# A change to a kernel

A Trainium2 kernel in Tile. Each change is traced through the code before it is run; then its result is given, and at the end why.

## The inputs

From the reference program:

~~~python
kernel_name = 'mk_pixart_seq_d2_seqx_r4_3214d6'
~~~

The reference program's inputs, by name, type and shape:

~~~text
x: float32 [32, 128, 256]
cond_1024: float32 [32, 256]
ctx_1024: float32 [32, 128, 256]
mask_BxS2_bf0: bool [32, 128]
L0_xcond_ada_w: float32 [256, 1536]
L0_xcond_ada_b: float32 [1536]
L0_xcond_qkv_w: float32 [256, 768]
L0_xcond_qkv_b: float32 [768]
L0_xcond_sa_proj_w: float32 [256, 256]
L0_xcond_sa_proj_b: float32 [256]
L0_xcond_q_w: float32 [256, 256]
L0_xcond_q_b: float32 [256]
L0_xcond_kv_w: float32 [256, 512]
L0_xcond_kv_b: float32 [512]
L0_xcond_ca_proj_w: float32 [256, 256]
L0_xcond_ca_proj_b: float32 [256]
L0_xcond_fc1_w: float32 [256, 1024]
L0_xcond_fc1_b: float32 [1024]
L0_xcond_fc2_w: float32 [1024, 256]
L0_xcond_fc2_b: float32 [256]
L1_xcond_ln1_w: float32 [512, 256]
L1_xcond_ln1_b: float32 [512]
L1_xcond_ln2_w: float32 [512, 256]
L1_xcond_ln2_b: float32 [512]
L1_xcond_ln3_w: float32 [512, 256]
L1_xcond_ln3_b: float32 [512]
L1_xcond_qkv_w: float32 [768, 256]
L1_xcond_sa_out_w: float32 [256, 256]
L1_xcond_q_w: float32 [256, 256]
L1_xcond_k_w: float32 [256, 256]
L1_xcond_v_w: float32 [256, 256]
L1_xcond_ca_out_w: float32 [256, 256]
L1_xcond_ffn_w1: float32 [1024, 256]
L1_xcond_ffn_b1: float32 [1024]
L1_xcond_ffn_w2: float32 [256, 1024]
L1_xcond_ffn_b2: float32 [256]
~~~

## The kernel

This version passes the check below. Lines that stand in the diff are not repeated here, as marked.

~~~python
from contextlib import ExitStack
import numpy as np
import concourse.bass as bass
import concourse.tile as tile
from concourse import mybir
from concourse._compat import with_exitstack
from concourse.masks import make_identity
F32 = mybir.dt.float32
U8 = mybir.dt.uint8
AF = mybir.ActivationFunctionType
ALU = mybir.AluOpType
AX = mybir.AxisListType
PSUM = bass.MemoryType.PSUM
P = 128
B, S, D, H, HD, DF = 32, 128, 256, 16, 16, 1024
KC = D // P
FC = DF // P
GB = 4
GT = GB * S
# ... lines 20 to 30 stand in the diff
    def pool(name, bufs, **kw):
# ... lines 32 to 39 stand in the diff
    ident = const.tile([P, P], F32, name="ident")
# ... lines 41 to 54 stand in the diff
        n = v.shape[0] // P
        t = const.tile([P, n], F32, name=f"c_{name}")
        with nc.allow_non_contiguous_dma(reason="short bias vectors, once"):
            nc.sync.dma_start(out=t, in_=v.rearrange("(c p) -> p c", p=P))
        return t
    mods = {}
    gates = {}
    with tc.tile_pool(name="prep", bufs=1) as prep:
        cond = prep.tile([B, D], F32, name="cond")
        nc.sync.dma_start(out=cond, in_=a["cond_1024"])
        ada = prep.tile([P, KC, 6 * D], F32, name="ada")
        nc.sync.dma_start(out=ada, in_=a["L0_xcond_ada_w"].rearrange("(c p) n -> p c n", p=P))
        lnw = []
        for i in (1, 2, 3):
            t = prep.tile([P, KC, 2 * D], F32, name=f"lnw{i}")
            nc.scalar.dma_start(out=t, in_=a[f"L1_xcond_ln{i}_w"].rearrange("(c p) n -> p c n", p=P))
            lnw.append(t)
        ada_bc = load_cols("L0_xcond_ada_b")
        ln_bc = [load_cols(f"L1_xcond_ln{i}_b") for i in (1, 2, 3)]
        silu = prep.tile([B, D], F32, name="silu")
        nc.scalar.activation(silu, cond, AF.Silu)
        embT = {}
        for name, src in (("raw", cond), ("silu", silu)):
            ps = mm([P, KC, B], f"ps_emb_{name}")
            for c in range(KC):
                nc.tensor.transpose(ps[:, c, :], src[:, c * P:(c + 1) * P], ident[:B, :B])
            t = prep.tile([P, KC, B], F32, name=f"embT_{name}")
            nc.vector.tensor_copy(t, ps)
            embT[name] = t
        def modulation(name, w, emb, bias, col, one):
            ps = mm([P, KC, B], f"ps_mod_{name}")
            t = const.tile([P, KC, B], F32, name=f"mod_{name}")
            for c in range(KC):
                at = col + c * P
                for k in range(KC):
                    nc.tensor.matmul(
                        ps[:, c, :], lhsT=w[:, k, at:at + P], rhs=embT[emb][:, k, :],
                        start=(k == 0), stop=(k == KC - 1),
                    )
            for c in range(KC):
                b = bias[:, col // P + c:col // P + c + 1]
                nc.vector.tensor_scalar(t[:, c, :], ps[:, c, :], b, 1.0 if one else 0.0, ALU.add, ALU.add)
            return t
        for name, at in (("sa", 0), ("ff", 3)):
            mods["L0", name] = (
                modulation(f"{name}_scale", ada, "silu", ada_bc, (at + 1) * D, True),
                modulation(f"{name}_shift", ada, "silu", ada_bc, at * D, False),
            )
        for i in (1, 2, 3):
            mods["L1", i] = (
                modulation(f"ln{i}_gamma", lnw[i - 1], "raw", ln_bc[i - 1], 0, True),
                modulation(f"ln{i}_beta", lnw[i - 1], "raw", ln_bc[i - 1], D, False),
            )
        ada_b = a["L0_xcond_ada_b"]
        for name, at in (("sa", 2 * D), ("ff", 5 * D)):
            gbias = prep.tile([B, D], F32, name=f"gbias_{name}")
            nc.sync.dma_start(out=gbias, in_=ada_b[at:at + D].partition_broadcast(B))
            ps = mm([B, D], f"ps_gate_{name}")
            for k in range(KC):
                nc.tensor.matmul(ps, lhsT=embT["silu"][:, k, :], rhs=ada[:, k, at:at + D],
                                 start=(k == 0), stop=(k == KC - 1))
            t = prep.tile([B, D], F32, name=f"gate_{name}")
            nc.vector.tensor_tensor(t, ps, gbias, ALU.add)
# ... lines 118 to 144 stand in the diff
    w_q = load_weight("L0_xcond_q_w", D, D)
    w_kv = load_weight("L0_xcond_kv_w", D, 2 * D)
# ... lines 147 to 154 stand in the diff
    c_qkv = load_cols("L0_xcond_qkv_b")
    c_q = load_cols("L0_xcond_q_b")
# ... lines 157 to 441 stand in the diff
    nc = bacc.Bacc("TRN2", target_bir_lowering=False, num_devices=1)
    arrays, args = {}, {}
    for name, v in {**inputs, **_constants()}.items():
# ... lines 445 to 455 stand in the diff
~~~

## The check

Each version is built for the chip and then run in the instruction-level simulator with its race detector on. The run must end, and the outputs must be finite and agree with the reference within bounds. A version can fail by a data race, a semaphore race, a deadlock, NaN or inf, wrong values, a read of memory that it has not written, or a refusal by the build. The simulator fills memory that was never written with NaN and refuses most reads of bytes that still belong to an earlier tile. Tile gives a tile its slot at its first write; tiles of one tag take their slots in the order in which the code first writes them, while other ready work may be reordered; a deadlock over slots is found when the kernel is built.

## Change 1, to the kernel above

~~~diff
--- before.py
+++ after.py
@@ -20,11 +20,66 @@
 NG = B // GB
 SCALE = HD ** -0.5
 BIG = 3.0e38
-LEAD = 10
+NS = 2
+R, C = 4, 4
+TOP, MASK = 1, 9
+class Clock:
+    HOP, TABLE, PACE = 0.15, 1.3, 1.25
+    def __init__(self):
+        self.free = dict.fromkeys(("pe", "dve", "act", "pool", "sp"), 0.0)
+        self.slots = {"sc": [0.0], "at": [0.0, 0.0], "mm": [0.0, 0.0]}
+        self.table = None
+    def run(self, engine, ready, took):
+        if engine == "pe":
+            took *= self.PACE
+        end = max(ready + self.HOP, self.free[engine]) + took
+        self.free[engine] = end
+        return end
+    def act(self, ready, took, table=None):
+        if table and table != self.table:
+            took += self.TABLE
+            self.table = table
+        return self.run("act", ready, took)
+    def dma(self, ready, took=2.3):
+        self.free["sp"] = max(ready + self.HOP, self.free["sp"]) + 0.06
+        return self.free["sp"] + took
+    def slot(self, kind):
+        return min(self.slots[kind]) if kind else 0.0
+    def hold(self, kind, until):
+        at = self.slots[kind]
+        at[at.index(min(at))] = until
+class Tasks:
+    def __init__(self, clock):
+        self.clock = clock
+        self.waiting = []
+    def spawn(self, gen):
+        self.step([gen, None])
+    def step(self, task):
+        task[1] = next(task[0], None)
+        if task[1] is not None:
+            self.waiting.append(task)
+    def run(self):
+        while self.waiting:
+            def start(task):
+                ready, kind, _ = task[1]
+                return max(ready() if callable(ready) else ready, self.clock.slot(kind))
+            now = self.clock.free["pe"] + 0.05
+            task = min(self.waiting, key=lambda t: (0, t[1][2], start(t)) if start(t) <= now else (1, start(t), 0))
+            self.waiting.remove(task)
+            self.step(task)
 class Stream:
-    def __init__(self, pool, i):
-        self.one = pool(f"one{i}", 1)
-        self.x = pool(f"x{i}", 2)
+    def __init__(self, pool, const, i):
+        self.y = pool(f"y{i}", 2)
+        self.h = pool(f"h{i}", 3)
+        self.q = const.tile([P, C, GT], F32, name=f"queries{i}")
+        self.k = const.tile([P, C, GT], F32, name=f"keys{i}")
+        self.v = const.tile([P, GB, D, 2], F32, name=f"values{i}")
+        self.xt = const.tile([P, KC, GT], F32, name=f"xt{i}")
+        self.cxt = const.tile([P, KC, GT], F32, name=f"cxt{i}")
+    def pair(self, name):
+        return self.y.tile([P, 2, D], F32, tag="y", name=name)
+    def half(self, shape, name):
+        return self.h.tile(shape, F32, tag="h", name=name)
 @with_exitstack
 def two_blocks(ctx: ExitStack, tc: tile.TileContext, a: dict, out: bass.AP):
     nc = tc.nc
@@ -32,8 +87,9 @@
         return ctx.enter_context(tc.tile_pool(name=name, bufs=bufs, **kw))
     const = pool("const", 1)
     dram = pool("dram", 1, space=bass.MemoryType.DRAM)
-    ps_sc = pool("ps_sc", 2, space=PSUM)
-    ps_pt = pool("ps_pt", 2, space=PSUM)
+    dram2 = pool("dram2", 4, space=bass.MemoryType.DRAM)
+    ps_sc = pool("ps_sc", 1, space=PSUM)
+    ps_at = pool("ps_at", 2, space=PSUM)
     ps_mm = pool("ps_mm", 2, space=PSUM)
     def mm(shape, name):
         return ps_mm.tile(shape, F32, tag="mm", name=name)
@@ -41,14 +97,15 @@
     make_identity(nc, ident)
     neg_half = const.tile([P, GB], F32, name="neg_half")
     nc.gpsimd.memset(neg_half, -0.5)
+    tops = []
+    for i in range(2):
+        t = const.tile([P, R, P // R], F32, name=f"tops{i}")
+        nc.gpsimd.memset(t, 0.0)
+        tops.append(t)
     later = []
     def load_weight(name, rows, cols):
         t = const.tile([P, rows // P, cols], F32, name=f"w_{name}")
         later.append((t, a[name].rearrange("(c p) n -> p c n", p=P)))
-        return t
-    def load_rows(name, src, n):
-        t = const.tile([P, n], F32, name=f"r_{name}")
-        nc.sync.dma_start(out=t, in_=src.partition_broadcast(P))
         return t
     def load_cols(name):
         v = a[name]
@@ -118,27 +175,16 @@
             g = dram.tile([B, D], F32, name=f"gate_dram_{name}")
             nc.sync.dma_start(out=g, in_=t)
             gates[name] = g
-        padded = {}
-        raw = {}
-        for name, cols in (("qkv_w", 3 * D), ("q_w", D), ("k_w", D)):
-            if name == "qkv_w":
-                w1 = const.tile([P, KC, D], F32, name="w_L1_v1")
-                raw[name] = prep.tile([P, KC, 2 * D], F32, name="raw_qk")
-                src = a["L1_xcond_qkv_w"].rearrange("(c p) n -> p c n", p=P)
-                nc.scalar.dma_start(out=raw[name], in_=src[:, :, 0:2 * D])
-                nc.scalar.dma_start(out=w1, in_=src[:, :, 2 * D:3 * D])
-            else:
-                raw[name] = prep.tile([P, KC, D], F32, name=f"raw_{name}")
-                nc.scalar.dma_start(
-                    out=raw[name], in_=a[f"L1_xcond_{name}"].rearrange("(c p) n -> p c n", p=P))
-        for name, src, at in (("q1", "qkv_w", 0), ("k1", "qkv_w", D), ("q2", "q_w", 0), ("k2", "k_w", 0)):
-            t = const.tile([P, KC, H, 2 * HD], F32, name=f"pad_{name}")
-            for k in range(KC):
-                w = raw[src][:, k, at:at + D].rearrange("p (h d) -> p h d", d=HD)
-                nc.gpsimd.tensor_copy(t[:, k, :, 0:16], w)
-                nc.gpsimd.tensor_copy(t[:, k, :, 16:24], w[:, :, 8:16])
-                nc.gpsimd.tensor_copy(t[:, k, :, 24:32], w[:, :, 0:8])
-            padded[name] = t.rearrange("p k h d -> p k (h d)")
+        m8 = prep.tile([B, S], U8, name="m8")
+        nc.sync.dma_start(out=m8, in_=a["mask_BxS2_bf0"])
+        mf = prep.tile([B, S], F32, name="mf")
+        nc.vector.tensor_scalar(mf, m8, -BIG, None, ALU.mult)
+        masks = dram.tile([B, S], F32, name="mask_dram")
+        nc.sync.dma_start(out=masks, in_=mf)
+        zf = prep.tile([B, S], F32, name="zf")
+        nc.gpsimd.memset(zf, 0.0)
+        zeros = dram.tile([B, S], F32, name="zero_dram")
+        nc.sync.dma_start(out=zeros, in_=zf)
     w_qkv = const.tile([P, KC, 3 * D], F32, name="w_qkv")
     nc.sync.dma_start(out=w_qkv, in_=a["L0_xcond_qkv_w"].rearrange("(c p) n -> p c n", p=P))
     w_sa = load_weight("L0_xcond_sa_proj_w", D, D)
@@ -147,8 +193,11 @@
     w_ca = load_weight("L0_xcond_ca_proj_w", D, D)
     w_fc1 = load_weight("L0_xcond_fc1_w", D, DF)
     w_fc2 = load_weight("L0_xcond_fc2_w", DF, D)
+    w1_qkv = load_weight("L1_xcond_qkv_w", D, 3 * D)
     w1_sa = load_weight("L1_xcond_sa_out_w", D, D)
-    w1_v2 = load_weight("L1_xcond_v_w", D, D)
+    w1_q = load_weight("L1_xcond_q_w", D, D)
+    w1_k = load_weight("L1_xcond_k_w", D, D)
+    w1_v = load_weight("L1_xcond_v_w", D, D)
     w1_ca = load_weight("L1_xcond_ca_out_w", D, D)
     w1_f1 = load_weight("L1_xcond_ffn_w1", D, DF)
     w1_f2 = load_weight("L1_xcond_ffn_w2", DF, D)
@@ -157,285 +206,399 @@
     c_kv = load_cols("L0_xcond_kv_b")
     c_fc1 = load_cols("L0_xcond_fc1_b")
     c_f1 = load_cols("L1_xcond_ffn_b1")
-    r_v = load_rows("v", a["L0_xcond_qkv_b"][2 * D:3 * D], D)
+    def load_rows(name, src, n):
+        t = const.tile([P, n], F32, name=f"r_{name}")
+        nc.sync.dma_start(out=t, in_=src.partition_broadcast(P))
+        return t
     r_sa = load_rows("sa", a["L0_xcond_sa_proj_b"], D)
-    r_vc = load_rows("vc", a["L0_xcond_kv_b"][D:2 * D], D)
     r_ca = load_rows("ca", a["L0_xcond_ca_proj_b"], D)
     r_fc2 = load_rows("fc2", a["L0_xcond_fc2_b"], D)
     r_f2 = load_rows("f2", a["L1_xcond_ffn_b2"], D)
-    rope = const.tile([P, S], F32, name="rope")
+    rope = const.tile([P, 2, 2, S], F32, name="rope")
     nc.sync.dma_start(out=rope, in_=a["rope"])
-    fold = const.tile([P, P], F32, name="fold")
-    nc.sync.dma_start(out=fold, in_=a["fold"])
-    parity = const.tile([P, 2], F32, name="parity")
-    nc.sync.dma_start(out=parity, in_=a["parity"])
-    p_p = pool("p_p", 3)
+    rows = const.tile([P, C + 1], F32, name="rows")
+    nc.sync.dma_start(out=rows, in_=a["rows"])
+    streams = [Stream(pool, const, i) for i in range(NS)]
+    xs = pool("xs", NS + 1)
+    p_p = pool("p_p", 4)
+    p_a = pool("p_a", 2)
     p_s = pool("p_s", 4)
-    streams = [Stream(pool, i) for i in range(2)]
-    def bcast(v, n):
-        return v.unsqueeze(1).to_broadcast([P, n, v.shape[1]])
-    def normed_T(wm, x, eps, mod, g, name):
-        mv = p_s.tile([P, GB, 2], F32, tag="mv", name=f"mv_{name}")
-        for b in range(GB):
-            st = p_s.tile([P, 6], F32, tag="st", name=f"st_{name}_{b}")
-            nc.vector.bn_stats(st, x[:, b, :])
+    for i, wm in enumerate(streams):
+        eng = nc.vector if i == 0 else nc.gpsimd
+        for c in range(C):
+            eng.tensor_copy(wm.q[:, c, :], rows[:, C:C + 1].to_broadcast([P, GT]))
+            eng.tensor_copy(wm.k[:, c, :], rows[:, c:c + 1].to_broadcast([P, GT]))
+        eng.memset(wm.v, 1.0)
+    clock = Clock()
+    tasks = Tasks(clock)
+    def with_values(name, row, bias, w):
+        wide = p_a.tile([P, KC, P], F32, tag="qa", name=f"wide_{name}")
+        ps = mm([P, D], f"ps_bias_{name}")
+        for k in range(KC):
+            nc.vector.tensor_copy(wide[:, k, :], bias[:, k:k + 1].to_broadcast([P, P]))
+            nc.tensor.matmul(ps, lhsT=wide[:, k, :], rhs=w[:, k, :], start=(k == 0), stop=(k == KC - 1))
+        nc.vector.tensor_tensor(row, row, ps, ALU.add)
+    def normed_T(wm, x, p, ready, eps, mod, g, name):
+        mv = p_s.tile([P, 2, 2], F32, tag="mv", name=f"mv_{name}_{p}")
+        yield ready, None, 0
+        for b in range(2):
+            st = p_s.tile([P, 6], F32, tag="st", name=f"st_{name}_{p}_{b}")
+            nc.vector.bn_stats(st, x[:, 2 * p + b, :])
             nc.vector.bn_aggr(mv[:, b, :], st)
-        ve = p_s.tile([P, GB], F32, tag="ve", name=f"ve_{name}")
+        t = clock.run("dve", ready, 1.2)
+        ve = p_s.tile([P, 2], F32, tag="ve", name=f"ve_{name}_{p}")
         nc.gpsimd.tensor_scalar(ve, mv[:, :, 1], eps, None, ALU.add)
-        rstd = p_s.tile([P, GB], F32, tag="rstd", name=f"rstd_{name}")
-        nc.gpsimd.tensor_tensor(rstd, ve, neg_half, ALU.pow)
-        xn = wm.one.tile([P, GB, D], F32, tag="y", name=f"xn_{name}")
-        for b in range(GB):
-            nc.vector.tensor_scalar(xn[:, b, :], x[:, b, :], mv[:, b, 0:1], rstd[:, b:b + 1],
+        rstd = p_s.tile([P, 2], F32, tag="rstd", name=f"rstd_{name}_{p}")
+        nc.gpsimd.tensor_tensor(rstd, ve, neg_half[:, 0:2], ALU.pow)
+        t = clock.run("pool", t, 1.3)
+        yield t, None, 0
+        xn = wm.pair(f"xn_{name}_{p}")
+        for b in range(2):
+            nc.vector.tensor_scalar(xn[:, b, :], x[:, 2 * p + b, :], mv[:, b, 0:1], rstd[:, b:b + 1],
                                     ALU.subtract, ALU.mult)
-        yield
-        xt = wm.one.tile([P, KC, GT], F32, tag="xt", name=f"xt_{name}")
+        t = clock.run("dve", t, 1.0)
+        return (yield from transposed(wm.xt, xn, p, t, mod, g, f"{name}_{p}"))
+    def transposed(to, xn, p, t, mod, g, name):
+        yield t, "mm", 1
+        ps = mm([P, KC, 2, S], f"ps_xt_{name}")
         for c in range(KC):
-            ps = mm([P, GT], f"ps_xt_{name}_{c}")
-            for b in range(GB):
-                nc.tensor.transpose(ps[:, b * S:(b + 1) * S], xn[:, b, c * P:(c + 1) * P], ident)
-            if mod is None:
-                nc.vector.tensor_copy(xt[:, c, :], ps)
-                continue
+            for b in range(2):
+                nc.tensor.transpose(ps[:, c, b, :], xn[:, b, c * P:(c + 1) * P], ident)
+        t = clock.run("pe", t, 0.44)
+        cut = slice(2 * p * S, (2 * p + 2) * S)
+        if mod is None:
+            nc.scalar.copy(to[:, :, cut].rearrange("p c (b s) -> p c b s", s=S), ps)
+            t = clock.act(t, 0.6)
+        else:
             scale, shift = mod
-            for b in range(GB):
-                at = g * GB + b
-                cut = slice(b * S, (b + 1) * S)
-                if b % 2:
-                    nc.scalar.activation(xt[:, c, cut], ps[:, cut], AF.Identity,
-                                         bias=shift[:, c, at:at + 1], scale=scale[:, c, at:at + 1])
-                else:
-                    nc.vector.tensor_scalar(xt[:, c, cut], ps[:, cut], scale[:, c, at:at + 1],
-                                            shift[:, c, at:at + 1], ALU.mult, ALU.add)
-            yield
-        return xt
-    def rows_T(w, col, src, name):
-        ps = mm([P, GT], f"ps_{name}")
+            ends = []
+            for b in range(2):
+                for c in range(KC):
+                    at = g * GB + 2 * p + b
+                    one = to[:, c, (2 * p + b) * S:(2 * p + b + 1) * S]
+                    if c:
+                        nc.scalar.activation(one, ps[:, c, b, :], AF.Identity,
+                                             bias=shift[:, c, at:at + 1], scale=scale[:, c, at:at + 1])
+                        ends.append(clock.act(t, 0.45))
+                    else:
+                        nc.vector.tensor_scalar(one, ps[:, c, b, :], scale[:, c, at:at + 1],
+                                                shift[:, c, at:at + 1], ALU.mult, ALU.add)
+                        ends.append(clock.run("dve", t, 0.41))
+            t = max(ends)
+        clock.hold("mm", t)
+        return t
+    def rows_T(w, col, src, name, cut=slice(0, GT)):
+        ps = mm([P, cut.stop - cut.start], f"ps_{name}")
         for k in range(KC):
-            nc.tensor.matmul(ps, lhsT=w[:, k, col:col + P], rhs=src[:, k, :],
+            nc.tensor.matmul(ps, lhsT=w[:, k, col:col + P], rhs=src[:, k, cut],
                              start=(k == 0), stop=(k == KC - 1))
         return ps
-    def values(wm, w, col, src, bias, name):
-        v = wm.one.tile([P, GB, H, HD + 1], F32, tag="v", name=f"v_{name}")
-        nc.gpsimd.memset(v[:, :, :, HD:HD + 1], 1.0)
-        for b2 in range(0, GB, 2):
-            ps = mm([P, 2, D], f"ps_v_{name}_{b2}")
+    def values(wm, w, col, src, t, name):
+        for p in range(2):
+            yield t, "mm", 3
+            ps = mm([P, 2 * D], f"ps_v_{name}_{p}")
             for b in range(2):
                 for k in range(KC):
-                    nc.tensor.matmul(ps[:, b, :], lhsT=src[:, k, (b2 + b) * S:(b2 + b + 1) * S],
+                    nc.tensor.matmul(ps[:, b * D:(b + 1) * D], lhsT=src[:, k, (2 * p + b) * S:(2 * p + b + 1) * S],
                                      rhs=w[:, k, col:col + D], start=(k == 0), stop=(k == KC - 1))
+            end = clock.run("pe", t, 1.72)
+            nc.scalar.copy(wm.v[:, 2 * p:2 * p + 2, :, 0], ps.rearrange("p (b d) -> p b d", d=D))
+            end = clock.act(end, 0.6)
+            clock.hold("mm", end)
+        return end
+    def plain(to, wm, w, col, src, t, bias, name):
+        st = wm.half([P, KC, GT], f"st_{name}")
+        for c in range(KC):
+            yield t, "mm", 3
+            ps = rows_T(w, col + c * P, src, f"{name}_{c}")
+            end = clock.run("pe", t, 1.72)
+            at = col // P + c
+            nc.scalar.activation(st[:, c, :], ps, AF.Identity, bias=bias[:, at:at + 1])
+            end = clock.act(end, 0.69)
+            clock.hold("mm", end)
+            for e in range(2):
+                nc.sync.dma_start(out=to[0:P:2, 2 * c + e, :], in_=st[64 * e:64 * e + 64, c, :])
+                there = clock.dma(end)
+        return there
+    def turned(to, wm, w, col, src, t, name):
+        st = []
+        for e in range(2):
+            yield t, "mm", 3
+            ps = rows_T(w, col + e * P, src, f"{name}_{e}")
+            end = clock.run("pe", t, 1.72)
+            st.append(wm.half([P, 2, GT], f"st_{name}_{e}"))
+            nc.vector.tensor_tensor(
+                st[e].rearrange("p t (b s) -> p t b s", s=S),
+                ps.rearrange("p (b s) -> p b s", s=S).unsqueeze(1).to_broadcast([P, 2, GB, S]),
+                rope[:, e].unsqueeze(2).to_broadcast([P, 2, GB, S]), ALU.mult)
+            end = clock.run("dve", end, 1.22)
+            clock.hold("mm", end)
+        for e in range(2):
+            nc.gpsimd.tensor_tensor(st[0][:, e, :], st[0][:, e, :], st[1][:, e, :], ALU.add)
+            end = clock.run("pool", end, 1.27)
+            for c in range(C):
+                nc.sync.dma_start(out=to[2 * e:P:4, c, :], in_=st[0][32 * c:32 * c + 32, e, :])
+                there = clock.dma(end)
+        return there
+    count = [0]
+    def attention(wm, masked, t, name, done):
+        q, k, v = wm.q, wm.k, wm.v
+        ou, qa, pt = {}, {}, {}
+        t_top, t_qa, t_pt = {}, {}, {}
+        def group_rows(b, lhs, rhs, what):
+            sc = ps_sc.tile([P, R, C * S], F32, tag="sc", name=f"{what}_{name}_{b}")
+            for c in range(C):
+                for r in range(R):
+                    nc.tensor.matmul(sc[:, r, c * S:(c + 1) * S], lhsT=lhs(slice(32 * r, 32 * r + 32), c),
+                                     rhs=rhs(slice(32 * r, 32 * r + 32), c), start=True, stop=True)
+            return sc
+        top = {}
+        def maxima(b):
+            cut = slice(b * S, (b + 1) * S)
+            sc = group_rows(b, lambda p, c: q[p, c, cut], lambda p, c: k[p, c, cut], "s")
+            end = clock.run("pe", t, 0.9)
+            top[b] = tops[count[0] % len(tops)]
+            count[0] += 1
+            for r in range(0, R, 2):
+                nc.vector.tensor_reduce(top[b][:, r:r + 2, TOP:TOP + 2 * C:2],
+                                        sc[:, r:r + 2, :].rearrange("p r (c s) -> p r c s", s=S), AX.X, ALU.max)
+            if masked:
+                cols = top[b][:, :, TOP:TOP + 2 * C:2]
+                nc.vector.tensor_scalar(cols, cols, 2.0, 0.5, ALU.mult, ALU.mult)
+            t_top[b] = clock.run("dve", end, 2.55)
+            clock.hold("sc", t_top[b])
+        def queries(b):
+            cut = slice(b * S, (b + 1) * S)
+            ps = ps_at.tile([P, S], F32, tag="at", name=f"topT_{name}_{b}")
+            nc.tensor.transpose(ps, top[b].rearrange("p r i -> p (r i)"), ident)
+            end = clock.run("pe", t_top[b], 0.11)
+            qa[b] = p_a.tile([P, C, S], F32, tag="qa", name=f"qa_{name}_{b}")
+            nc.vector.tensor_tensor(qa[b], q[:, :, cut], ps.unsqueeze(1).to_broadcast([P, C, S]), ALU.subtract)
+            t_qa[b] = clock.run("dve", end, 0.69)
+            clock.hold("at", t_qa[b])
+        def exponentials(b):
+            cut = slice(b * S, (b + 1) * S)
+            sc = group_rows(b, lambda p, c: k[p, c, cut], lambda p, c: qa[b][p, c, :], "t")
+            end = clock.run("pe", t_qa[b], 0.9)
+            pt[b] = []
+            for r in range(0, R, 2):
+                e = p_p.tile([P, 2, C * S], F32, tag="pt", name=f"pt_{name}_{b}_{r}")
+                nc.scalar.activation(e, sc[:, r:r + 2, :], AF.Exp, scale=SCALE)
+                pt[b].append(e)
+            t_pt[b] = clock.act(end, 2.15, "exp")
+            clock.hold("sc", t_pt[b])
+        def products(b):
+            cut = slice(b % 2 * S, (b % 2 + 1) * S)
+            if b % 2 == 0:
+                ou[b // 2] = wm.half([P, C, 2 * S], f"ou_{name}_{b // 2}")
+            av = ps_at.tile([P, C * S], F32, tag="at", name=f"av_{name}_{b}")
+            for c in range(C):
+                for r in range(R):
+                    at = (R * c + r) * HD
+                    lhs = v[:, b, at:at + HD, :].rearrange("p d t -> p (d t)")
+                    nc.tensor.matmul(av[32 * r:32 * r + 32, c * S:(c + 1) * S], lhsT=lhs,
+                                     rhs=pt[b][r // 2][:, r % 2, c * S:(c + 1) * S], start=True, stop=True)
+            end = clock.run("pe", t_pt[b], 0.9)
+            nc.scalar.copy(ou[b // 2][:, :, cut], av.rearrange("p (c s) -> p c s", s=S))
+            end = clock.act(end, 0.6)
+            clock.hold("at", end)
+            return end
+        def over_sums(p, end):
+            cut = slice(2 * p * S, (2 * p + 2) * S)
+            n = 2 * S
+            w = H * n // P
+            yield end, None, 0
+            sums = dram2.tile([C, R, n], F32, tag="sums", name=f"sums_{name}_{p}")
+            nc.sync.dma_start(out=sums.rearrange("c r s -> r c s"), in_=ou[p][1:P:32, :, :])
+            at = clock.dma(end)
+            for c in range(C):
+                nc.sync.dma_start(out=wm.xt[64 * (c % 2):64 * (c % 2) + 64, c // 2, cut], in_=ou[p][0:P:2, c, :])
+                clock.dma(end)
+            yield at - 0.3, None, 0
+            few = p_s.tile([P, w], F32, tag="few", name=f"few_{name}_{p}")
+            nc.sync.dma_start(out=few, in_=sums.rearrange("c r (t w) -> (c r t) w", w=w))
+            at = clock.dma(at)
+            yield at, None, 0
+            nc.vector.reciprocal(few, few)
+            at = clock.run("dve", at, 0.4)
+            inv = dram2.tile([H, n], F32, tag="inv", name=f"inv_{name}_{p}")
+            nc.sync.dma_start(out=inv.rearrange("h (t w) -> (h t) w", w=w), in_=few)
+            at = clock.dma(at)
+            yield at - 0.3, None, 0
+            by = wm.half([P, KC, n], f"by_{name}_{p}")
+            for c in range(KC):
+                nc.sync.dma_start(out=by[:, c, :],
+                                  in_=inv[8 * c:8 * c + 8, :].unsqueeze(1).to_broadcast([8, HD, n]))
+                last = clock.dma(at, 2.8)
+            yield last, None, 0
+            nc.vector.tensor_tensor(wm.xt[:, :, cut], wm.xt[:, :, cut], by, ALU.mult)
+            done[p] = clock.run("dve", last, 0.65)
+        for b in range(GB + 2):
+            if b < GB:
+                yield t, "sc", 0
+                maxima(b)
+            if b >= 2:
+                yield t_pt[b - 2], "at", 2
+                end = products(b - 2)
+                if b % 2:
+                    tasks.spawn(over_sums(b // 2 - 1, end))
+            if 1 <= b <= GB:
+                yield t_qa[b - 1], "sc", 0
+                exponentials(b - 1)
+            if b < GB:
+                yield t_top[b], "at", 0
+                queries(b)
+    def project(wm, x, lhs, n, w, p, ready, bias, gate, name):
+        cut = slice(2 * p, 2 * p + 2)
+        if bias is not None:
             for b in range(2):
-                to = v[:, b2 + b, :, 0:HD]
-                frm = ps[:, b, :].rearrange("p (h d) -> p h d", d=HD)
-                if bias is None:
-                    nc.scalar.copy(to, frm)
+                if gate is None:
+                    nc.gpsimd.tensor_tensor(x[:, 2 * p + b, :], x[:, 2 * p + b, :], bias, ALU.add)
                 else:
-                    nc.vector.tensor_tensor(to, frm, bias.rearrange("p (h d) -> p h d", d=HD), ALU.add)
-            yield
-        return v
-    def plain_qk(wm, wq, qcol, qsrc, qb, wk, kcol, ksrc, kb, name):
-        q = wm.one.tile([P, KC, GT], F32, tag="q", name=f"q_{name}")
-        k = wm.one.tile([P, KC, 2, GT], F32, tag="k", name=f"k_{name}")
-        for c in range(KC):
-            ps = rows_T(wq, qcol + c * P, qsrc, f"q_{name}_{c}")
-            nc.scalar.activation(q[:, c, :], ps, AF.Identity, bias=qb[:, qcol // P + c:qcol // P + c + 1])
-            ps = rows_T(wk, kcol + c * P, ksrc, f"k_{name}_{c}")
-            for e in range(2):
-                nc.vector.tensor_scalar(k[:, c, e, :], ps, kb[:, kcol // P + c:kcol // P + c + 1],
-                                        parity[:, e:e + 1], ALU.add, ALU.mult)
-            yield
-        def scores(b, half):
-            sc = ps_sc.tile([P, 2, 4 * S], F32, tag="sc", name=f"sc_{name}_{b}_{half}")
-            cut = slice(b * S, (b + 1) * S)
-            for c in range(KC):
-                for r in range(2):
-                    at = 32 * (2 * half + r)
-                    nc.tensor.matmul(sc[:, r, c * 2 * S:(c + 1) * 2 * S], lhsT=q[at:at + 32, c, cut],
-                                     rhs=k[at:at + 32, c, :, cut], start=True, stop=True)
-            return sc, [c * 8 + (2 * half + r) * 2 + e for r in range(2) for c in range(2) for e in range(2)]
-        return scores
-    def rotary_qk(wm, wq, qsrc, wk, ksrc, name):
-        n = 2 * KC
-        q = wm.one.tile([P, n, GT], F32, tag="q", name=f"q_{name}")
-        k = wm.one.tile([P, n, GT], F32, tag="k", name=f"k_{name}")
-        def turned(to, ps):
-            nc.vector.tensor_tensor(to.rearrange("p (b s) -> p b s", s=S),
-                                    ps.rearrange("p (b s) -> p b s", s=S), bcast(rope, GB), ALU.mult)
-        for c in range(n):
-            ps = rows_T(wk, c * P, ksrc, f"k_{name}_{c}")
-            ku = wm.one.tile([P, GT], F32, tag="z", name=f"ku_{name}_{c}", bufs=2)
-            turned(ku, ps)
-            ps = rows_T(wq, c * P, qsrc, f"q_{name}_{c}")
-            turned(q[:, c, :], ps)
-            ps = mm([P, GT], f"ps_kf_{name}_{c}")
-            nc.tensor.matmul(ps, lhsT=fold, rhs=ku, start=True, stop=True)
-            nc.scalar.copy(k[:, c, :], ps)
-            yield
-        def scores(b, half):
-            sc = ps_sc.tile([P, 2, 4 * S], F32, tag="sc", name=f"sc_{name}_{b}_{half}")
-            cut = slice(b * S, (b + 1) * S)
-            for c in range(n):
-                for r in range(2):
-                    at = 32 * (2 * half + r)
-                    nc.tensor.matmul(sc[:, r, c * S:(c + 1) * S], lhsT=q[at:at + 32, c, cut],
-                                     rhs=k[at:at + 32, c, cut], start=True, stop=True)
-            return sc, [c * 4 + 2 * half + r for r in range(2) for c in range(n)]
-        return scores
-    def attention(wm, scores, v, maskb, name):
-        ot = wm.one.tile([P, KC, GT], F32, tag="y", name=f"ot_{name}")
-        for b in range(GB):
-            av = mm([P, H, HD + 1], f"av_{name}_{b}")
-            for half in range(2):
-                sc, heads = scores(b, half)
-                sc = sc.rearrange("p r (j s) -> p (r j) s", s=S)
-                n = len(heads)
-                p = p_p.tile([P, n, S], F32, tag="p", name=f"p_{name}_{b}_{half}")
-                frm = sc
-                if maskb is not None:
-                    nc.vector.tensor_tensor(p, sc, bcast(maskb[:, b, :], n), ALU.add)
-                    frm = p
-                top = p_s.tile([P, n], F32, tag="top", name=f"top_{name}_{b}_{half}")
-                nc.vector.tensor_reduce(top, frm, AX.X, ALU.max)
-                if maskb is not None:
-                    nc.vector.tensor_scalar(top, top, 2.0, 0.5, ALU.mult, ALU.mult)
-                nc.vector.tensor_tensor(p, frm, top.unsqueeze(2).to_broadcast([P, n, S]), ALU.subtract)
-                nc.scalar.activation(p, p, AF.Exp, scale=SCALE)
-                for j0 in range(0, n, 4):
-                    ps = ps_pt.tile([P, 4, S], F32, tag="pt", name=f"pt_{name}_{b}_{half}_{j0}")
-                    for j in range(4):
-                        nc.tensor.transpose(ps[:, j, :], p[:, j0 + j, :], ident)
-                    pt = p_p.tile([P, 4, S], F32, tag="ptS", name=f"ptS_{name}_{b}_{half}_{j0}")
-                    nc.scalar.copy(pt, ps)
-                    for j in range(4):
-                        h = heads[j0 + j]
-                        nc.tensor.matmul(av[:, h, :], lhsT=pt[:, j, :], rhs=v[:, b, h, :],
-                                         start=True, stop=True)
-            rs = p_s.tile([P, H, 1], F32, tag="rs", name=f"rs_{name}_{b}")
-            nc.vector.reciprocal(rs, av[:, :, HD:HD + 1])
-            o = wm.one.tile([P, H, HD], F32, tag="o", name=f"o_{name}_{b}", bufs=2)
-            nc.vector.tensor_tensor(o, av[:, :, 0:HD], rs.to_broadcast([P, H, HD]), ALU.mult)
-            of = o.rearrange("p h d -> p (h d)")
-            ps = mm([P, KC, S], f"ps_ot_{name}_{b}")
-            for c in range(KC):
-                nc.tensor.transpose(ps[:, c, :], of[:, c * P:(c + 1) * P], ident)
-            nc.scalar.copy(ot[:, :, b * S:(b + 1) * S], ps)
-            yield
-        return [ot[:, c, :] for c in range(KC)]
-    def project(wm, x, lhs, n, w, bias, gate, name):
-        if bias is not None:
-            for b in range(GB):
-                if gate is None:
-                    nc.gpsimd.tensor_tensor(x[:, b, :], x[:, b, :], bias, ALU.add)
-                else:
-                    gb = wm.one.tile([P, D], F32, tag="o", name=f"gb_{name}_{b}", bufs=2)
+                    gb = p_a.tile([P, D], F32, tag="gb", name=f"gb_{name}_{p}_{b}")
                     nc.gpsimd.tensor_tensor(gb, gate[:, b, :], bias, ALU.mult)
-                    nc.gpsimd.tensor_tensor(x[:, b, :], x[:, b, :], gb, ALU.add)
-        y = wm.x.tile([P, GB, D], F32, tag="x", name=f"x_{name}")
-        for b2 in range(0, GB, 2):
-            ps = mm([P, 2, D], f"ps_{name}_{b2}")
-            for b in range(2):
-                for k in range(n):
-                    nc.tensor.matmul(ps[:, b, :], lhsT=lhs[k][:, (b2 + b) * S:(b2 + b + 1) * S],
-                                     rhs=w[:, k, :], start=(k == 0), stop=(k == n - 1))
-            cut = slice(b2, b2 + 2)
-            if gate is None:
-                nc.vector.tensor_tensor(y[:, cut, :], ps, x[:, cut, :], ALU.add)
-            else:
-                t = wm.one.tile([P, 2, D], F32, tag="z", name=f"gt_{name}_{b2}", bufs=2)
-                nc.vector.tensor_tensor(t, ps, gate[:, cut, :], ALU.mult)
-                nc.gpsimd.tensor_tensor(y[:, cut, :], t, x[:, cut, :], ALU.add)
-            yield
-        return y
-    def feed_forward(wm, x, xt, w1, b1, w2, b2, gate, name):
+                    nc.gpsimd.tensor_tensor(x[:, 2 * p + b, :], x[:, 2 * p + b, :], gb, ALU.add)
+                    clock.run("pool", 0.0, 0.8)
+                clock.run("pool", 0.0, 0.8)
+        yield ready, "mm", 1
+        t = ready() if callable(ready) else ready
+        ps = mm([P, 2, D], f"ps_{name}_{p}")
+        for b in range(2):
+            for k in range(n):
+                nc.tensor.matmul(ps[:, b, :], lhsT=lhs(k, b), rhs=w[:, k, :], start=(k == 0), stop=(k == n - 1))
+        t = clock.run("pe", t, 0.86 * n)
+        if gate is None:
+            nc.vector.tensor_tensor(x[:, cut, :], ps, x[:, cut, :], ALU.add)
+            t = clock.run("dve", t, 0.69)
+            clock.hold("mm", t)
+        else:
+            nc.vector.tensor_tensor(gate, ps, gate, ALU.mult)
+            t = clock.run("dve", t, 0.69)
+            clock.hold("mm", t)
+            nc.gpsimd.tensor_tensor(x[:, cut, :], gate, x[:, cut, :], ALU.add)
+            t = clock.run("pool", t, 1.27)
+        return t
+    def fed_forward(wm, x, p, t, w1, b1, w2, b2, gate, name):
         ht = []
-        for tag in ("q", "k"):
-            t = wm.one.tile([P, FC // 2, GT], F32, tag=tag, name=f"ht_{tag}_{name}")
-            ht += [t[:, f, :] for f in range(FC // 2)]
         for f in range(FC):
-            ps = rows_T(w1, f * P, xt, f"h_{name}_{f}")
-            nc.scalar.activation(ht[f], ps, AF.Gelu, bias=b1[:, f:f + 1])
-            if f % 2:
-                yield
-        return (yield from project(wm, x, ht, FC, w2, b2, gate, name))
+            yield t, "mm", 3
+            if f % (FC // 2) == 0:
+                ht.append(wm.half([P, FC // 2, 2 * S], f"ht_{name}_{p}_{f}"))
+            ps = rows_T(w1, f * P, wm.xt, f"h_{name}_{p}_{f}", slice(2 * p * S, (2 * p + 2) * S))
+            end = clock.run("pe", t, 0.86)
+            nc.scalar.activation(ht[-1][:, f % (FC // 2), :], ps, AF.Gelu, bias=b1[:, f:f + 1])
+            end = clock.act(end, 0.42, "gelu")
+            clock.hold("mm", end)
+        def lhs(k, b):
+            return ht[k // (FC // 2)][:, k % (FC // 2), b * S:(b + 1) * S]
+        return (yield from project(wm, x, lhs, FC, w2, p, end, b2, gate, name))
     def load_gate(wm, which, g):
-        t = wm.one.tile([P, GB, D], F32, tag="gate", name=f"gate_{which}_{g}")
-        nc.sync.dma_start(out=t, in_=gates[which][g * GB:(g + 1) * GB, :].partition_broadcast(P))
-        return t
-    def group(wm, g):
+        both = []
+        for p in range(2):
+            at = g * GB + 2 * p
+            both.append(wm.pair(f"gate_{which}_{g}_{p}"))
+            nc.sync.dma_start(out=both[p], in_=gates[which][at:at + 2, :].partition_broadcast(P))
+            clock.dma(0.0)
+        return both
+    def mask_row(wm, src, g):
+        row = src.rearrange("b s -> (b s)")[g * GT:(g + 1) * GT].unsqueeze(0).unsqueeze(0)
+        nc.sync.dma_start(out=wm.k[MASK:P:32, :, :], in_=row.to_broadcast([R, C, GT]))
+        clock.dma(0.0)
+    def load_group(wm, g):
         bs = slice(g * GB, (g + 1) * GB)
-        x = wm.x.tile([P, GB, D], F32, tag="x", name=f"xin_{g}")
+        x = xs.tile([P, GB, D], F32, tag="x", name=f"x_{g}")
         nc.sync.dma_start(out=x, in_=a["x"][bs].rearrange("b s d -> s b d"))
-        cx = wm.one.tile([P, GB, D], F32, tag="y", name=f"cx_{g}")
-        nc.sync.dma_start(out=cx, in_=a["ctx_1024"][bs].rearrange("b s d -> s b d"))
-        m8 = wm.one.tile([P, GB, S], U8, tag="m8", name=f"m8_{g}")
-        nc.sync.dma_start(out=m8, in_=a["mask_BxS2_bf0"][bs, :].partition_broadcast(P))
-        maskb = wm.one.tile([P, GB, S], F32, tag="maskb", name=f"maskb_{g}")
-        nc.vector.tensor_scalar(maskb, m8, -BIG, None, ALU.mult)
-        gate_sa = load_gate(wm, "sa", g)
-        cxt = wm.one.tile([P, KC, GT], F32, tag="cxt", name=f"cxt_{g}")
-        for c in range(KC):
-            ps = mm([P, GT], f"ps_cxt_{g}_{c}")
-            for b in range(GB):
-                nc.tensor.transpose(ps[:, b * S:(b + 1) * S], cx[:, b, c * P:(c + 1) * P], ident)
-            nc.vector.tensor_copy(cxt[:, c, :], ps)
-            yield
+        end = clock.dma(clock.free["pe"], 5.0)
+        cx = []
+        for p in range(2):
+            cx.append(wm.pair(f"cx_{g}_{p}"))
+            at = g * GB + 2 * p
+            nc.sync.dma_start(out=cx[p], in_=a["ctx_1024"][at:at + 2].rearrange("b s d -> s b d"))
+            end = clock.dma(clock.free["pe"], 5.0)
+        return x, cx, end
+    def attended(wm, x, masked, ts, w, bias, gate, eps, mod, g, name, then):
+        done = {}
+        yield from attention(wm, masked, ts, name, done)
+        if masked:
+            mask_row(wm, zeros, 0)
+        out = []
+        for p in range(2):
+            def lhs(k, b):
+                return wm.xt[:, k, (2 * p + b) * S:(2 * p + b + 1) * S]
+            t = yield from project(wm, x, lhs, KC, w, p, lambda: done.get(p, 1e9), bias,
+                                   gate[p] if gate else None, name)
+            out.append((yield from normed_T(wm, x, p, t, eps, mod, g, then)))
+        return out
+    def group(wm, g, loaded):
+        x, cx, end = loaded
+        for p in range(2):
+            t_cxt = yield from transposed(wm.cxt, cx[p], p, end, None, g, f"cx_{g}_{p}")
+        t = 0.0
+        for p in range(2):
+            t = yield from normed_T(wm, x, p, end, 1e-6, mods["L0", "sa"], g, f"a{g}")
         n = f"a{g}"
-        xt = yield from normed_T(wm, x, 1e-6, mods["L0", "sa"], g, n)
-        scores = yield from plain_qk(wm, w_qkv, 0, xt, c_qkv, w_qkv, D, xt, c_qkv, n)
-        v = yield from values(wm, w_qkv, 2 * D, xt, r_v, n)
-        o = yield from attention(wm, scores, v, None, n)
-        x = yield from project(wm, x, o, KC, w_sa, r_sa, gate_sa, n)
-        gate_ff = load_gate(wm, "ff", g)
+        gate = load_gate(wm, "sa", g)
+        yield from plain(wm.q, wm, w_qkv, 0, wm.xt, t, c_qkv, f"q_{n}")
+        tk = yield from plain(wm.k, wm, w_qkv, D, wm.xt, t, c_qkv, f"k_{n}")
+        yield from values(wm, w_qkv, 2 * D, wm.xt, t, n)
+        ts = yield from attended(wm, x, False, tk, w_sa, r_sa, gate, 1e-6, None, g, n, f"b{g}")
         n = f"b{g}"
-        xt = yield from normed_T(wm, x, 1e-6, None, g, n)
-        scores = yield from plain_qk(wm, w_q, 0, xt, c_q, w_kv, 0, cxt, c_kv, n)
-        v = yield from values(wm, w_kv, D, cxt, r_vc, n)
-        o = yield from attention(wm, scores, v, maskb, n)
-        x = yield from project(wm, x, o, KC, w_ca, r_ca, None, n)
+        yield from plain(wm.k, wm, w_kv, 0, wm.cxt, t_cxt, c_kv, f"k_{n}")
+        mask_row(wm, masks, g)
+        tq = yield from plain(wm.q, wm, w_q, 0, wm.xt, ts[1], c_q, f"q_{n}")
+        yield from values(wm, w_kv, D, wm.cxt, t_cxt, n)
+        ts = yield from attended(wm, x, True, tq, w_ca, r_ca, None, 1e-6, mods["L0", "ff"], g, n, f"c{g}")
         n = f"c{g}"
-        xt = yield from normed_T(wm, x, 1e-6, mods["L0", "ff"], g, n)
-        x = yield from feed_forward(wm, x, xt, w_fc1, c_fc1, w_fc2, r_fc2, gate_ff, n)
+        gate = load_gate(wm, "ff", g)
+        td = []
+        for p in range(2):
+            t = yield from fed_forward(wm, x, p, ts[p], w_fc1, c_fc1, w_fc2, r_fc2, gate[p], n)
+            td.append((yield from normed_T(wm, x, p, t, 1e-5, mods["L1", 1], g, f"d{g}")))
         n = f"d{g}"
-        xt = yield from normed_T(wm, x, 1e-5, mods["L1", 1], g, n)
-        scores = yield from rotary_qk(wm, padded["q1"], xt, padded["k1"], xt, n)
-        v = yield from values(wm, w1, 0, xt, None, n)
-        o = yield from attention(wm, scores, v, None, n)
-        x = yield from project(wm, x, o, KC, w1_sa, None, None, n)
+        yield from turned(wm.q, wm, w1_qkv, 0, wm.xt, td[1], f"q_{n}")
+        tk = yield from turned(wm.k, wm, w1_qkv, D, wm.xt, td[1], f"k_{n}")
+        yield from values(wm, w1_qkv, 2 * D, wm.xt, td[1], n)
+        ts = yield from attended(wm, x, False, tk, w1_sa, None, None, 1e-5, mods["L1", 2], g, n, f"e{g}")
         n = f"e{g}"
-        xt = yield from normed_T(wm, x, 1e-5, mods["L1", 2], g, n)
-        scores = yield from rotary_qk(wm, padded["q2"], xt, padded["k2"], cxt, n)
-        v = yield from values(wm, w1_v2, 0, cxt, None, n)
-        o = yield from attention(wm, scores, v, None, n)
-        x = yield from project(wm, x, o, KC, w1_ca, None, None, n)
+        yield from turned(wm.k, wm, w1_k, 0, wm.cxt, t_cxt, f"k_{n}")
+        tq = yield from turned(wm.q, wm, w1_q, 0, wm.xt, ts[1], f"q_{n}")
+        yield from values(wm, w1_v, 0, wm.cxt, t_cxt, n)
+        ts = yield from attended(wm, x, False, tq, w1_ca, None, None, 1e-5, mods["L1", 3], g, n, f"f{g}")
         n = f"f{g}"
-        xt = yield from normed_T(wm, x, 1e-5, mods["L1", 3], g, n)
-        x = yield from feed_forward(wm, x, xt, w1_f1, c_f1, w1_f2, r_f2, None, n)
-        nc.sync.dma_start(out=out[bs].rearrange("b s d -> s b d"), in_=x)
-    def stream(i):
-        for g in range(i, NG, 2):
-            yield from group(streams[i], g)
-    running = [stream(0), stream(1)]
-    next(running[0])
+        loaded = load_group(wm, g + NS) if g + NS < NG else None
+        for p in range(2):
+            t = yield from fed_forward(wm, x, p, ts[p], w1_f1, c_f1, w1_f2, r_f2, None, n)
+            at = g * GB + 2 * p
+            yield t, None, 0
+            nc.sync.dma_start(out=out[at:at + 2].rearrange("b s d -> s b d"), in_=x[:, 2 * p:2 * p + 2, :])
+            clock.dma(t)
+        return loaded
+    def stream(i, loaded):
+        for g in range(i, NG, NS):
+            loaded = yield from group(streams[i], g, loaded)
+    loads = [load_group(streams[i], i) for i in range(NS)]
     for t, src in later:
         nc.sync.dma_start(out=t, in_=src)
-    for _ in range(1, LEAD):
-        next(running[0])
-    while running:
-        for r in list(running):
-            if next(r, True):
-                running.remove(r)
+    with_values("sa", r_sa, c_qkv[:, 2 * KC:3 * KC], w_sa)
+    with_values("ca", r_ca, c_kv[:, KC:2 * KC], w_ca)
+    for i in range(NS):
+        tasks.spawn(stream(i, loads[i]))
+    tasks.run()
 _TRANSPOSED = [f"L1_xcond_{n}" for n in (
     "ln1_w", "ln2_w", "ln3_w", "qkv_w", "sa_out_w", "q_w", "k_w", "v_w", "ca_out_w", "ffn_w1", "ffn_w2")]
+_TURNED = {"L1_xcond_qkv_w": 2, "L1_xcond_q_w": 1, "L1_xcond_k_w": 1}
 def _constants():
+    half = HD // 2
     row = np.arange(P)
-    half = HD // 2
     inv = 1.0 / np.float32(10000.0) ** (np.arange(half, dtype=np.float32) / np.float32(half))
     ang = np.arange(S, dtype=np.float32)[None, :] * inv[row % half][:, None].astype(np.float32)
-    sign = np.where(row % HD < half, -1.0, 1.0)[:, None]
-    rope = np.where((row % 32 < HD)[:, None], np.cos(ang), sign * np.sin(ang))
-    fold = (row[:, None] // 32 == row[None, :] // 32) & (row[:, None] % HD == row[None, :] % HD)
-    parity = np.stack([row // HD % 2 == 0, row // HD % 2 == 1], 1)
-    return {k: np.ascontiguousarray(v, np.float32) for k, v in (("rope", rope), ("fold", fold), ("parity", parity))}
+    cos, sin = np.cos(ang), np.sin(ang)
+    rope = np.stack([np.stack([cos, sin], 1), np.stack([-sin, cos], 1)], 1)
+    at = row % (P // R)
+    rows = np.stack([at == TOP + 2 * c for c in range(C)] + [at == MASK], 1)
+    return {k: np.ascontiguousarray(v, np.float32) for k, v in (("rope", rope), ("rows", rows))}
+def _halves_first(w):
+    return w.reshape(D, H, 2, HD // 2).transpose(0, 2, 1, 3).reshape(D, D)
 def kernel(**inputs):
     import concourse.bacc as bacc
     from concourse.bass_utils import run_bass_kernel_spmd
@@ -445,11 +608,14 @@
         v = np.asarray(v)
         if name in _TRANSPOSED:
             v = v.T
+        if name in _TURNED:
+            n = _TURNED[name]
+            v = np.concatenate([_halves_first(v[:, i * D:(i + 1) * D]) for i in range(n)] + [v[:, n * D:]], 1)
         v = np.ascontiguousarray(v)
         arrays[f"in_{name}"] = v
         args[name] = nc.dram_tensor(f"in_{name}", v.shape, mybir.dt.from_np(v.dtype), kind="ExternalInput").ap()
     out = nc.dram_tensor("out", (B, S, D), F32, kind="ExternalOutput").ap()
-    with tile.TileContext(nc) as tc:
+    with tile.TileContext(nc) as tc, tc.manual_schedule():
         two_blocks(tc, args, out)
     r = run_bass_kernel_spmd(nc, [arrays], core_ids=[0])
     return r.results[0]["out"]
~~~

### Trace

1. Hunks in order.
   - Helpers: `Clock` and `Tasks` replace `LEAD`, and `Stream` is rewritten. Fixed q/k/v/xt/cxt tiles are made per stream, plus pools `y` (2) and `h` (3).
   - Pools: `dram2` (4), `ps_sc` 1, `ps_at` 2, `ps_mm` 2. `tops` is two zeroed tiles.
   - Prep: padded weights go, and `mask_dram` and `zero_dram` come.
   - Weights: L1 weights are loaded whole.
   - Main body: interleaved heads at even partitions, maxima in rows 1, 3, 5, 7, the mask in row 9, and sums through DRAM. Tasks are interleaved by the clock.
   - Host: halves-first columns, new `rope` and `rows`, `manual_schedule()`.

2. PSUM space. `sc` is [P,4,512] fp32 = 8192 bytes = 4 banks, `at` takes 2 × 1 and `mm` takes 2 × 1. The sum is 8 of 8 banks, so it fits exactly.

3. SBUF in bytes.
   - Weights are 65536. Ident 512, mods 2560, tops 1024, rope 2048, rows of bias 4096 and small columns about 384 bring it to 76160.
   - Fixed stream tiles are 2 × (8192·3 + 4096·2) = 65536, giving 141696.
   - `y` and `h` are 2 × (4096 + 12288) = 32768, giving 174464. `xs` 3 × 4096 gives 186752.
   - `p_p` 16384 gives 203136. `p_a` 2·2048 + 2·1024 gives 209280. `p_s` about 1024 gives 210304.
   - The Trainium skill puts usable space near 208 KiB = 212992. It fits with about 2.6 KiB left; prep is closed before the stream pools open.

4. Do row tiles share a bank? `sc[:, r, c * S:(c + 1) * S]` puts row tile r in bank r for every c. The skill's PSUM page warns only of different row tiles in one bank. In `av`, r selects the output quadrant 32r and all 128 rows contract, so these are column tiles, which may share. Every group has `start=True, stop=True`, or closes before the next start in its bank.

5. Head layout. `to[0:P:2, 2 * c + e, :]` takes 64 rows of st, so chunk j holds heads 4j..4j+3 and head 4j+r sits at partitions 32r+2d. Odd rows come from `rows`: q has 1 at row 9, and k chunk c has 1 at row 1+2c. `tops` columns 1,3,5,7 are written and the rest stay zero. After the transpose, qa row 1+2c' is minus the maximum of chunk c', and k chunk c picks only its own. Row 9 of q stays 1 and k row 9 is 0 or the mask. Every partition of q, k and v is initialised before the first read.

6. Mask: `mask_row` writes partitions 9, 41, 73, 105 after `plain` for k, and zeros are restored after the masked attention. For a partly masked row, the masked score is about -3e38, so exp gives 0. The `2.0, 0.5` step overflows only when the whole row is masked, as the removed code did.

7. Rotary: e=0 gives [cos, sin] and e=1 gives [-sin, cos]. Their sum is x1·cos − x2·sin and x1·sin + x2·cos. The host's `_halves_first` puts 8 values of 16 heads in each half. Destination `2 * e:P:4` with j=0..31 gives head 4c + j//8 in row group r, and q and k agree.

8. Values and sums. lhs has 32 columns (d t), so even rows are products and odd rows are sums. `ou[p][1:P:32]` yields R rows, stored as c, r, s, which is head order. w = 16·256/128 = 32, so `few` is [128,32]. `by[:, c, :]` expands 8 heads by 16. Even rows go to `xt` at 64(c%2), chunk c//2, which is column 64c+16r+d. The value bias passes through softmax unchanged and is added as bias·w by `with_values`, after the `later` loads.

9. Are `tops` clobbered? One stream could take two maxima while the other has one outstanding. Any wrong shift is constant over the keys of a query and cancels against the sum. The waiting-list order also serves the older task on ties. Only a very distant maximum would matter.

10. Slots, with program order fixed.
    - `mm`, `sc` and `at` tiles are written and drained inside one step.
    - `pt`: exponentials(b) follows products(b-1), so 2 tiles per stream are live and 4 in all. `qa`: 1 per stream, 2 in all. `few`, `sums` and `inv`: at most 4.
    - `h`: ou0, ou1 and by0 are three, and by1 comes after ou0's reads are issued. FF: two halves per p, freed by project.
    - `y`: gate[0] is last used by project 0, before xn of p 0. cx pairs are consumed before the first xn.

11. `xs` has 3 slots: x_0, x_1, x_2 fill them. x_3 needs x_0 to be stored first. `load_group(wm, g + NS)` runs before the last feed-forward of its group. If stream 1 gets there before stream 0 issues both stores of g=0, x_3 waits on a later store in the same SP queue, and the build would find a deadlock. The order depends on the modelled clock. Attention tasks have priorities 0 to 2 and feed-forward 3, so the leader in attention slows the follower, while the leader in feed-forward is itself slowed. Whether the lead reaches a whole feed-forward (about 34 µs of modelled PE time) cannot be worked out fully by hand. This stays open.

12. Does `project` start before `done`? Its ready value is 1e9 until `over_sums` finishes, and those tasks have finite starts, so they are picked first. `done[p]` is set before the read of `xt`.

13. Operands: GpSimd touches only SBUF, PSUM writes come only from TensorE, and the DMAs step partitions in dim 0 alone.

14. Weighing: layout, banks, values and the other slots close. The riskiest access is the first write of x_3 into the third-slot pool, which rests on stream order. No printed line forces that order, so a deadlock is the main threat. The rest is consistent enough that a pass is narrowly the likelier forecast, the closing line being the store at the end of `group` coming before the reload.

Verdict before the run: it passes the check (chance of passing: 60 in 100).

### Result

The version deadlocked.

~~~text
DeadlockException: Deadlock detected!
Tile x_3_3986 (needed by I-3987, InstDMACopy from kernel.py::510) is waiting for a slot of tag 'x' of pool 'xs' (bufs=3); all of that tag's slots are held by x_0_316, x_1_322, x_2_3871.
If the tiles on a line above must be live at the same time, raise bufs= for their tag or give some of them another tag.
  line 618, in kernel: with tile.TileContext(nc) as tc, tc.manual_schedule():
~~~

## Trying a fix

Step 11 left this open. Its guarded case occurred: `x_3` asks for tag `x` of `xs` while `x_0`, `x_1` and `x_2` hold all 3 slots, so stream 1 reached its prefetch before stream 0 issued its last store. The prefetch can be made to depend on a free slot; a fourth slot adds 4096 bytes to 210304 and exceeds 212992.

~~~diff
--- before.py
+++ after.py
@@ -566,6 +566,9 @@
         ts = yield from attended(wm, x, False, tq, w1_ca, None, None, 1e-5, mods["L1", 3], g, n, f"f{g}")
         n = f"f{g}"
-        loaded = load_group(wm, g + NS) if g + NS < NG else None
-        for p in range(2):
+        loaded = None
+        for p in range(2):
+            if loaded is None and g + NS < NG and live[0] <= NS:
+                live[0] += 1
+                loaded = load_group(wm, g + NS)
             t = yield from fed_forward(wm, x, p, ts[p], w1_f1, c_f1, w1_f2, r_f2, None, n)
             at = g * GB + 2 * p
@@ -573,8 +576,13 @@
             nc.sync.dma_start(out=out[at:at + 2].rearrange("b s d -> s b d"), in_=x[:, 2 * p:2 * p + 2, :])
             clock.dma(t)
+        live[0] -= 1
+        if loaded is None and g + NS < NG:
+            live[0] += 1
+            loaded = load_group(wm, g + NS)
         return loaded
     def stream(i, loaded):
         for g in range(i, NG, NS):
             loaded = yield from group(streams[i], g, loaded)
+    live = [NS]
     loads = [load_group(streams[i], i) for i in range(NS)]
     for t, src in later:
~~~

`live` starts at 2, rises with each load and falls once both stores of a group are issued, so it never passes 3, and every new `x` tile finds a slot whose last use already stands earlier. A stream without a free slot loads after its own stores. No space is added, and the `y` pairs are idle at all three load points. The remaining risk is a fault hidden behind the deadlock: the shared `tops`, or values never yet simulated. Chance of passing: 66 in 100.

The patched version passed the check.

The pass confirms that loading under the `live` count removes the deadlock, and that this task order passes the simulator; the patched version was not run on a chip. The patch cures the fault. It gives up an overlap where no slot is free: that stream's x and both `cx` pairs are loaded later, in places only after its own stores. The sharing of the two `tops` is unchanged, and this pass does not show it safe in another order.

## Why change 1 failed

Under `manual_schedule()` each engine's instructions keep program order, and a tile needs a free slot at its first write. A slot whose last use stands later in that order, on the same engine as that write, cannot free it. The rule is the check's rule on slots, applied to the trace's fixed order.

Before the change each stream had its own `pool(f"x{i}", 2)`. `group` loaded x at its start, after the previous group of that stream had issued its store. Neither stream could take a slot from the other.

On a chip. The build stops while the instructions are being ordered, so no program exists and nothing reaches a chip.

The trace in hindsight. Step 11 found the right place and condition, then left it open. Step 14 closed it with a false line: "the store at the end of `group` coming before the reload". In the failing code `load_group(wm, g + NS)` stands before the loop that holds the stores.

Counting there was enough to see the danger: two old tiles plus two new ones against `NS + 1` = 3. Safety needed stream 0 to lead by about a whole feed-forward, some 34 modelled µs of PE time. Both streams are spawned together, and no line forces such a lead. Step 11 also underweighed its own fact: ready attention steps of the follower, at priorities 0 to 2, go ahead of the leader's steps at 3 in the loop of `fed_forward` (its `project` step is at 1) and shrink the lead.

The byte total of step 3 recounts at 210304.

To carry over. When interleaved streams share a pool and prefetch before their last store, count old plus new tiles for all streams at once. If the count exceeds `bufs`, look for what puts the last use of an old tile before the first write of each new one that has no free slot, such as a forced lead or a count of live tiles, before calling it safe.
